# DLRM tower kernel: single pair buffer with staged low columns moved by DMA, six layer-1 chunks instead of eight, wider VectorE transposes and a two-bank PSUM evacuation on ScalarE

A Trainium2 kernel in raw Bass, reviewed for correctness before it was run.

## The reference

~~~python
import numpy as np
import jax
import jax.numpy as jnp
def _softmax(x, axis=-1):
    return jax.nn.softmax(x, axis=axis)
def _gelu(x):
    return jax.nn.gelu(x, approximate=True)
def _silu(x):
    return jax.nn.silu(x)
def _sigmoid(x):
    return jax.nn.sigmoid(x)
def _layernorm(x, axis=-1, eps=1e-05):
    m = jnp.mean(x, axis=axis, keepdims=True)
    v = jnp.var(x, axis=axis, keepdims=True)
    return (x - m) / jnp.sqrt(v + eps)
def _scatter_add(tgt, idx, src, axis=0):
    return tgt.at[idx].add(src)
def _segment_sum(src, seg, n):
    return jax.ops.segment_sum(src, seg, n)
kernel_name = 'mk_dlrm_tower_d1_rec_r8_85b26d'
def setup_inputs(seed: int=0):
    np.random.seed(seed)
    _w = jnp.asarray
    def _rec_inputs():
        import jax
        import jax.numpy as jnp
        _tk = jax.random.key(seed)
        dense_ctx = jax.random.normal(jax.random.fold_in(_tk, 190), (2048, 16), jnp.float32)
        ids = jnp.stack([jax.random.randint(jax.random.fold_in(_tk, 200 + f), (2048,), 0, v, jnp.int32) for f, v in enumerate([1250, 1250, 12500, 12500, 1000, 1250, 12500, 1000, 1000, 12500, 1250, 1250, 1250, 1000, 1250, 1250, 1000, 1250, 1000, 1250, 1250, 12500, 1250, 12500, 1250, 12500, 1250, 12500, 1250, 1000, 1000, 1000])], axis=1)
        tbl_0 = 0.05 * jax.random.normal(jax.random.fold_in(_tk, 500 + 0), (1250, 256), jnp.float32)
        tbl_1 = 0.05 * jax.random.normal(jax.random.fold_in(_tk, 500 + 1), (1250, 256), jnp.float32)
        tbl_2 = 0.05 * jax.random.normal(jax.random.fold_in(_tk, 500 + 2), (12500, 256), jnp.float32)
        tbl_3 = 0.05 * jax.random.normal(jax.random.fold_in(_tk, 500 + 3), (12500, 256), jnp.float32)
        tbl_4 = 0.05 * jax.random.normal(jax.random.fold_in(_tk, 500 + 4), (1000, 256), jnp.float32)
        tbl_5 = 0.05 * jax.random.normal(jax.random.fold_in(_tk, 500 + 5), (1250, 256), jnp.float32)
        tbl_6 = 0.05 * jax.random.normal(jax.random.fold_in(_tk, 500 + 6), (12500, 256), jnp.float32)
        tbl_7 = 0.05 * jax.random.normal(jax.random.fold_in(_tk, 500 + 7), (1000, 256), jnp.float32)
        tbl_8 = 0.05 * jax.random.normal(jax.random.fold_in(_tk, 500 + 8), (1000, 256), jnp.float32)
        tbl_9 = 0.05 * jax.random.normal(jax.random.fold_in(_tk, 500 + 9), (12500, 256), jnp.float32)
        tbl_10 = 0.05 * jax.random.normal(jax.random.fold_in(_tk, 500 + 10), (1250, 256), jnp.float32)
        tbl_11 = 0.05 * jax.random.normal(jax.random.fold_in(_tk, 500 + 11), (1250, 256), jnp.float32)
        tbl_12 = 0.05 * jax.random.normal(jax.random.fold_in(_tk, 500 + 12), (1250, 256), jnp.float32)
        tbl_13 = 0.05 * jax.random.normal(jax.random.fold_in(_tk, 500 + 13), (1000, 256), jnp.float32)
        tbl_14 = 0.05 * jax.random.normal(jax.random.fold_in(_tk, 500 + 14), (1250, 256), jnp.float32)
        tbl_15 = 0.05 * jax.random.normal(jax.random.fold_in(_tk, 500 + 15), (1250, 256), jnp.float32)
        tbl_16 = 0.05 * jax.random.normal(jax.random.fold_in(_tk, 500 + 16), (1000, 256), jnp.float32)
        tbl_17 = 0.05 * jax.random.normal(jax.random.fold_in(_tk, 500 + 17), (1250, 256), jnp.float32)
        tbl_18 = 0.05 * jax.random.normal(jax.random.fold_in(_tk, 500 + 18), (1000, 256), jnp.float32)
        tbl_19 = 0.05 * jax.random.normal(jax.random.fold_in(_tk, 500 + 19), (1250, 256), jnp.float32)
        tbl_20 = 0.05 * jax.random.normal(jax.random.fold_in(_tk, 500 + 20), (1250, 256), jnp.float32)
        tbl_21 = 0.05 * jax.random.normal(jax.random.fold_in(_tk, 500 + 21), (12500, 256), jnp.float32)
        tbl_22 = 0.05 * jax.random.normal(jax.random.fold_in(_tk, 500 + 22), (1250, 256), jnp.float32)
        tbl_23 = 0.05 * jax.random.normal(jax.random.fold_in(_tk, 500 + 23), (12500, 256), jnp.float32)
        tbl_24 = 0.05 * jax.random.normal(jax.random.fold_in(_tk, 500 + 24), (1250, 256), jnp.float32)
        tbl_25 = 0.05 * jax.random.normal(jax.random.fold_in(_tk, 500 + 25), (12500, 256), jnp.float32)
        tbl_26 = 0.05 * jax.random.normal(jax.random.fold_in(_tk, 500 + 26), (1250, 256), jnp.float32)
        tbl_27 = 0.05 * jax.random.normal(jax.random.fold_in(_tk, 500 + 27), (12500, 256), jnp.float32)
        tbl_28 = 0.05 * jax.random.normal(jax.random.fold_in(_tk, 500 + 28), (1250, 256), jnp.float32)
        tbl_29 = 0.05 * jax.random.normal(jax.random.fold_in(_tk, 500 + 29), (1000, 256), jnp.float32)
        tbl_30 = 0.05 * jax.random.normal(jax.random.fold_in(_tk, 500 + 30), (1000, 256), jnp.float32)
        tbl_31 = 0.05 * jax.random.normal(jax.random.fold_in(_tk, 500 + 31), (1000, 256), jnp.float32)
        _rk = jax.random.fold_in(_tk, 7)
        W_top1 = 0.0441942 * jax.random.normal(jax.random.fold_in(_tk, 801), (512, 512), jnp.float32)
        W_top2 = 0.0441942 * jax.random.normal(jax.random.fold_in(_tk, 802), (512, 256), jnp.float32)
        W_top3 = 0.0625 * jax.random.normal(jax.random.fold_in(_tk, 803), (256, 1), jnp.float32)
        b_top1 = jnp.zeros((512,), jnp.float32)
        b_top2 = jnp.zeros((256,), jnp.float32)
        return (dense_ctx, ids, tbl_0, tbl_1, tbl_2, tbl_3, tbl_4, tbl_5, tbl_6, tbl_7, tbl_8, tbl_9, tbl_10, tbl_11, tbl_12, tbl_13, tbl_14, tbl_15, tbl_16, tbl_17, tbl_18, tbl_19, tbl_20, tbl_21, tbl_22, tbl_23, tbl_24, tbl_25, tbl_26, tbl_27, tbl_28, tbl_29, tbl_30, tbl_31, W_top1, b_top1, W_top2, b_top2, W_top3)
    dense_ctx, ids, tbl_0, tbl_1, tbl_2, tbl_3, tbl_4, tbl_5, tbl_6, tbl_7, tbl_8, tbl_9, tbl_10, tbl_11, tbl_12, tbl_13, tbl_14, tbl_15, tbl_16, tbl_17, tbl_18, tbl_19, tbl_20, tbl_21, tbl_22, tbl_23, tbl_24, tbl_25, tbl_26, tbl_27, tbl_28, tbl_29, tbl_30, tbl_31, W_top1, b_top1, W_top2, b_top2, W_top3 = _rec_inputs()
    def _L0_rec_setup():
        import jax, jax.numpy as jnp
        import numpy as np
        B, N, D = (1024, 32, 256)
        key = jax.random.key(seed)
        x = jax.random.normal(key, (B, N, D), dtype=jnp.float32)
        return {'x': x}
    _L0_rec_all = _L0_rec_setup()
    _L0_rec_in = {k: v for k, v in _L0_rec_all.items() if k in ()}
    del _L0_rec_all
    return {'dense_ctx': dense_ctx, 'ids': ids, 'tbl_0': tbl_0, 'tbl_1': tbl_1, 'tbl_2': tbl_2, 'tbl_3': tbl_3, 'tbl_4': tbl_4, 'tbl_5': tbl_5, 'tbl_6': tbl_6, 'tbl_7': tbl_7, 'tbl_8': tbl_8, 'tbl_9': tbl_9, 'tbl_10': tbl_10, 'tbl_11': tbl_11, 'tbl_12': tbl_12, 'tbl_13': tbl_13, 'tbl_14': tbl_14, 'tbl_15': tbl_15, 'tbl_16': tbl_16, 'tbl_17': tbl_17, 'tbl_18': tbl_18, 'tbl_19': tbl_19, 'tbl_20': tbl_20, 'tbl_21': tbl_21, 'tbl_22': tbl_22, 'tbl_23': tbl_23, 'tbl_24': tbl_24, 'tbl_25': tbl_25, 'tbl_26': tbl_26, 'tbl_27': tbl_27, 'tbl_28': tbl_28, 'tbl_29': tbl_29, 'tbl_30': tbl_30, 'tbl_31': tbl_31, 'W_top1': W_top1, 'b_top1': b_top1, 'W_top2': W_top2, 'b_top2': b_top2, 'W_top3': W_top3}
def reference(dense_ctx, ids, tbl_0, tbl_1, tbl_2, tbl_3, tbl_4, tbl_5, tbl_6, tbl_7, tbl_8, tbl_9, tbl_10, tbl_11, tbl_12, tbl_13, tbl_14, tbl_15, tbl_16, tbl_17, tbl_18, tbl_19, tbl_20, tbl_21, tbl_22, tbl_23, tbl_24, tbl_25, tbl_26, tbl_27, tbl_28, tbl_29, tbl_30, tbl_31, W_top1, b_top1, W_top2, b_top2, W_top3):
    import jax
    import jax.numpy as jnp
    def _L0_rec_ref(x):
        import jax, jax.numpy as jnp
        import numpy as np
        B, N, D = (1024, 32, 256)
        b, n, d = x.shape
        iu, ju = jnp.triu_indices(n, k=1)
        dots = jnp.einsum('bnd,bmd->bnm', x, x)
        return dots[:, iu, ju]
    e = jnp.stack([tbl_0[ids[:, 0]], tbl_1[ids[:, 1]], tbl_2[ids[:, 2]], tbl_3[ids[:, 3]], tbl_4[ids[:, 4]], tbl_5[ids[:, 5]], tbl_6[ids[:, 6]], tbl_7[ids[:, 7]], tbl_8[ids[:, 8]], tbl_9[ids[:, 9]], tbl_10[ids[:, 10]], tbl_11[ids[:, 11]], tbl_12[ids[:, 12]], tbl_13[ids[:, 13]], tbl_14[ids[:, 14]], tbl_15[ids[:, 15]], tbl_16[ids[:, 16]], tbl_17[ids[:, 17]], tbl_18[ids[:, 18]], tbl_19[ids[:, 19]], tbl_20[ids[:, 20]], tbl_21[ids[:, 21]], tbl_22[ids[:, 22]], tbl_23[ids[:, 23]], tbl_24[ids[:, 24]], tbl_25[ids[:, 25]], tbl_26[ids[:, 26]], tbl_27[ids[:, 27]], tbl_28[ids[:, 28]], tbl_29[ids[:, 29]], tbl_30[ids[:, 30]], tbl_31[ids[:, 31]]], axis=1)
    z = _L0_rec_ref(e)
    z = z.reshape(z.shape[0], -1)
    h = jnp.concatenate([z, dense_ctx], axis=1)
    h = jnp.maximum(h @ W_top1 + b_top1, 0.0)
    h = jnp.maximum(h @ W_top2 + b_top2, 0.0)
    y = h @ W_top3
    return y
_drawn_inputs = setup_inputs
def setup_inputs(seed=0):
    import zlib
    import numpy as np
    out = dict(_drawn_inputs(seed))
    spreads = {'b_top1': (0.0, 0.1), 'b_top2': (0.0, 0.1)}
    factors = {}
    for name, (base, spread) in spreads.items():
        noise = np.random.default_rng([zlib.crc32(name.encode()), seed]).standard_normal(out[name].shape)
        drawn = base * np.exp(spread * noise) if base else spread * noise
        out[name] = jnp.asarray(drawn.astype(out[name].dtype))
    for name, factor in factors.items():
        out[name] = (out[name] * factor).astype(out[name].dtype)
    return out
~~~

## The kernel before

This version passed the check below.

~~~python
from contextlib import ExitStack
import concourse.bass as bass
from concourse import mybir
F32 = mybir.dt.float32
F32R = mybir.dt.float32r
I32 = mybir.dt.int32
U32 = mybir.dt.uint32
ALU = mybir.AluOpType
ACT = mybir.ActivationFunctionType
P = 128
def dlrm_tower(nc, dense_t, ids, last_ids, tables, w1, b1_t, w2, b2_t, w3_t, out):
    NB, NF = ids.shape
    D = tables[0].shape[1]
    ND = dense_t.shape[0]
    H1, H2 = w2.shape
    TILES = NB // P
    HALVES = D // P
    FPS = 4
    SUBS = NF // FPS
    QUADS = P // NF
    FILLS = 4
    GPF = P // QUADS // FILLS // 2
    KC = NF // QUADS
    M1C, M2C = H1 // P, H2 // P
    PICKS = last_ids.shape[0]
    V = tables[-1].shape[0]
    VC = 8
    VP = V // VC
    SQ = 32
    TURNS = SUBS - 1
    assert HALVES == 2 and NF == 32 and TILES % 2 == 0 and TILES >= 6
    assert GPF * P == 512 and 2 * FILLS == SUBS == 2 * M1C and VP * VC == V and VP <= P
    assert PICKS * D == 512 and all(t.shape[0] == V for t in tables[NF - PICKS:])
    with ExitStack() as ctx:
        def sb(name, shape, dt=F32):
            return ctx.enter_context(nc.sbuf_tensor(name, shape, dt))
        def pb(name, shape):
            return ctx.enter_context(nc.psum_tensor(name, shape, F32))
        def sem(name):
            return ctx.enter_context(nc.semaphore(name))
        index = [sb(f"index{p}", [P, NF], U32) for p in range(2)]
        rows = sb("rows", [P, NF, D])
        cols = [sb(f"cols{p}", [P, HALVES, P, NF]) for p in range(2)]
        pairs = [sb(f"pairs{p}", [P, KC, P]) for p in range(2)]
        hidden1 = sb("hidden1", [P, M1C, P])
        hidden2 = sb("hidden2", [P, M2C, P])
        score = [sb(f"score{p}", [P, 1]) for p in range(2)]
        w1_sb = sb("w1_sb", [P, KC, H1])
        w2_sb = sb("w2_sb", [P, M1C, H2])
        w3_sb = sb("w3_sb", [P, M2C])
        b1_sb = sb("b1_sb", [P, M1C])
        b2_sb = sb("b2_sb", [P, M2C])
        identity = sb("identity", [P, P])
        row_number = sb("row_number", [VP, VC])
        last_id = [sb(f"last_id{p}", [VP, PICKS, P], I32) for p in range(2)]
        one_hot = sb("one_hot", [VP, PICKS, VC, P], F32R)
        table_hi = sb("table_hi", [VP, PICKS, VC, D], F32R)
        table_lo = sb("table_lo", [VP, PICKS, VC, D], F32R)
        table_raw = cols[1][0:VP, 1, :, :].rearrange("p b f -> p (b f)")[:, 0:PICKS * VC * D]\
            .rearrange("p (t c d) -> p t c d", t=PICKS, c=VC)
        ps_turn = [[pb(f"ps_turn{c}{k}", [P, FPS, P]) for k in range(2)] for c in range(HALVES)]
        ps_gram = [pb(f"ps_gram{h}", [P, GPF, QUADS, NF - 1]) for h in range(2)]
        ps_l1 = pb("ps_l1", [P, M1C, P])
        ps_l23 = pb("ps_l23", [P, 512])
        index_loaded = [sem(f"index_loaded{p}") for p in range(2)]
        gathered = [sem(f"gathered{u}") for u in range(SUBS)]
        transposed = [sem(f"transposed{c}") for c in range(HALVES)]
        cols_ready = [sem(f"cols_ready{c}") for c in range(HALVES)]
        squares_ready = sem("squares_ready")
        gram_done = [sem(f"gram_done{h}") for h in range(2)]
        pairs_ready = [sem(f"pairs_ready{h}") for h in range(2)]
        dense_loaded = [sem(f"dense_loaded{p}") for p in range(2)]
        l1_done, l2_done, l3_done = sem("l1_done"), sem("l2_done"), sem("l3_done")
        hidden1_ready, hidden2_ready, score_ready = sem("hidden1_ready"), sem("hidden2_ready"), sem("score_ready")
        stored = [sem(f"stored{p}") for p in range(2)]
        gather_started = sem("gather_started")
        identity_zeroed, identity_ready = sem("identity_zeroed"), sem("identity_ready")
        w1_zeroed, pairs_zeroed = sem("w1_zeroed"), sem("pairs_zeroed")
        w1_loaded, w_loaded = sem("w1_loaded"), sem("w_loaded")
        table_loaded, hi_ready, table_ready = sem("table_loaded"), sem("hi_ready"), sem("table_ready")
        numbers_ready = sem("numbers_ready")
        last_id_loaded = [sem(f"last_id_loaded{p}") for p in range(2)]
        one_hot_ready, picked, picked_ready = sem("one_hot_ready"), sem("picked"), sem("picked_ready")
        block = ctx.enter_context(nc.Block())
        w1_loads = []
        for i in range(NF):
            first = i * (2 * NF - 1 - i) // 2
            for q in range(QUADS):
                c0 = max(0, i + 1 - KC * q)
                if c0 < KC:
                    w1_loads.append((NF * q + i, c0, first + KC * q + c0 - i - 1, KC - c0))
        N_PAIRS = NF * (NF - 1) // 2
        W1_TOTAL = 16 * (len(w1_loads) + 1)
        out_v = out.rearrange("(t p) o -> t p o", p=P)
        ids_v = ids.rearrange("(t p) f -> t p f", p=P)
        last_ids_v = last_ids.rearrange("f (t b) -> t f b", b=P)
        dense_v = dense_t.rearrange("d (t b) -> t d b", b=P)
        @block.sync
        def _(sp):
            def load_index(n, p):
                sp.dma_start(index[p][:, :], ids_v[n].bitcast(U32)).then_inc(index_loaded[p], 16)
            def load_last_id(n, p):
                sp.dma_start(last_id[p][:, :], last_ids_v[n].unsqueeze(0).broadcast_to([VP, PICKS, P])).then_inc(last_id_loaded[p], 16)
            def load_dense(n, p):
                sp.dma_start(pairs[p][0:ND, 0, :], dense_v[n]).then_inc(dense_loaded[p], 16)
            def store(n, p):
                sp.wait_ge(score_ready, n + 1)
                sp.dma_start(out_v[n], score[p][:, :]).then_inc(stored[p], 16)
            load_index(0, 0)
            load_index(1, 1)
            for t in range(PICKS):
                sp.dma_start(table_raw[:, t, :, :], tables[NF - PICKS + t].rearrange("(p c) d -> p c d", c=VC)
                             ).then_inc(table_loaded, 16)
            load_last_id(0, 0)
            load_last_id(1, 1)
            sp.dma_start(b1_sb[:, :], b1_t).then_inc(w_loaded, 16)
            sp.dma_start(b2_sb[:, :], b2_t).then_inc(w_loaded, 16)
            sp.dma_start(w3_sb[:, :], w3_t).then_inc(w_loaded, 16)
            sp.dma_start(w2_sb[:, :, :], w2.rearrange("(m p) n -> p m n", p=P)).then_inc(w_loaded, 16)
            sp.wait_ge(pairs_zeroed, 1)
            load_dense(0, 0)
            load_dense(1, 1)
            sp.wait_ge(w1_zeroed, 1)
            for part, c0, row, n in w1_loads:
                sp.dma_start(w1_sb[part:part + 1, c0:c0 + n, :],
                             w1[row:row + n, :].rearrange("(a c) n -> a c n", a=1)).then_inc(w1_loaded, 16)
            sp.dma_start(w1_sb[0:ND, 0, :], w1[N_PAIRS:N_PAIRS + ND, :]).then_inc(w1_loaded, 16)
            def refill_indices(n, p):
                sp.wait_ge(transposed[1], TURNS * (n - 1))
                sp.wait_ge(squares_ready, n - 1)
                load_index(n, p)
                sp.wait_ge(one_hot_ready, n - 1)
                load_last_id(n, p)
            def refill_dense(n, p):
                sp.wait_ge(l1_done, n - 1)
                load_dense(n, p)
            def step(n, p):
                refill_indices(n + 2, p)
                refill_dense(n, p)
                store(n - 2, p)
            refill_indices(2, 0)
            refill_indices(3, 1)
            with sp.Fori(1, TILES // 2 - 1) as i:
                step(2 * i, 0)
                step(2 * i + 1, 1)
            for n in (TILES - 2, TILES - 1):
                refill_dense(n, n % 2)
                store(n - 2, n % 2)
            store(TILES - 2, 0)
            store(TILES - 1, 1)
            for p in range(2):
                sp.wait_ge(stored[p], 16 * (TILES // 2))
        @block.gpsimd
        def _(pool):
            def gather(p, u):
                for field in range(FPS * u, min(FPS * (u + 1), NF - PICKS)):
                    pool.indirect_dma_start(
                        out=rows[:, field, :], out_offset=None, in_=tables[field],
                        in_offset=bass.IndirectOffsetOnAxis(ap=index[p][:, field:field + 1], axis=0),
                    ).then_inc(gathered[u], 16)
            def gather_tile(n, p, fresh=False):
                if not fresh:
                    pool.wait_ge(squares_ready, n)
                    pool.wait_ge(transposed[1], TURNS * (n - 1) + SUBS // 2 - 1)
                pool.wait_ge(index_loaded[p], 8 * (n - p) + 16)
                pool.sem_inc(gather_started, 1)
                for u in range(SUBS // 2):
                    gather(p, u)
                if not fresh:
                    pool.wait_ge(transposed[1], TURNS * n)
                    pool.sem_inc(gather_started, 1)
                for u in range(SUBS // 2, SUBS):
                    gather(p, u)
            pool.memset(identity[:, :], 0.0).then_inc(identity_zeroed, 1)
            pool.iota(row_number[:, :], [[1, VC]], base=0, channel_multiplier=VC,
                      allow_small_or_imprecise_dtypes=True).then_inc(numbers_ready, 1)
            pool.wait_ge(identity_zeroed, 1)
            pool.affine_select(out=identity[:, :], in_=identity[:, :], compare_op=ALU.not_equal, fill=1.0,
                               base=0, pattern=[[-1, P]], channel_multiplier=1).then_inc(identity_ready, 1)
            gather_tile(0, 0, fresh=True)
            gather_tile(1, 1)
            with pool.Fori(1, TILES // 2) as i:
                gather_tile(2 * i, 0)
                gather_tile(2 * i + 1, 1)
        @block.tensor
        def _(pe):
            def transposes(n, p, u, fresh=False):
                turn = u - 1
                gathers = min(FPS, NF - PICKS - FPS * u)
                pe.wait_ge(gathered[u], 16 * gathers * (n + 1))
                if u == SUBS - 1:
                    pe.wait_ge(picked_ready, n + 1)
                for c in range(HALVES):
                    if not fresh or turn >= 2:
                        pe.wait_ge(cols_ready[c], TURNS * n + turn - 1)
                    for f in range(FPS):
                        last = pe.transpose(ps_turn[c][(TURNS * p + turn) % 2][:, f, :],
                                            rows[:, FPS * u + f, c * P:(c + 1) * P], identity[:, :])
                    last.then_inc(transposed[c], 1)
            def pick(n, t, first=False):
                pe.wait_ge(one_hot_ready, n + 1)
                if first:
                    pe.wait_ge(table_ready, 1)
                for c in range(VC):
                    pe.matmul(ps_l23[:, t * D:(t + 1) * D], one_hot[:, t, c, :], table_hi[:, t, c, :],
                              start=(c == 0), stop=False)
                    last = pe.matmul(ps_l23[:, t * D:(t + 1) * D], one_hot[:, t, c, :], table_lo[:, t, c, :],
                                     start=False, stop=(c == VC - 1))
                if t == PICKS - 1:
                    last.then_inc(picked, 1)
            def gram(n, p, u, h, fresh=False):
                if u == 0 and h == 0:
                    for c in range(HALVES):
                        pe.wait_ge(cols_ready[c], TURNS * (n + 1))
                    pe.wait_ge(squares_ready, n + 1)
                if not fresh or u > 0:
                    pe.wait_ge(pairs_ready[h], FILLS * n + u)
                for g in range(GPF):
                    b = QUADS * (GPF * (2 * u + h) + g)
                    for c in range(HALVES):
                        last = pe.matmul(ps_gram[h][:, g, :, :], cols[p][:, c, b:b + QUADS, :],
                                         cols[p][:, c, b:b + QUADS, 1:NF], start=(c == 0), stop=(c == HALVES - 1))
                last.then_inc(gram_done[h], 1)
            def layer1(n, p, m, first=False):
                if m == 0:
                    for h in range(2):
                        pe.wait_ge(pairs_ready[h], FILLS * (n + 1))
                    pe.wait_ge(dense_loaded[p], 8 * (n - p) + 16)
                    if first:
                        pe.wait_ge(w1_loaded, W1_TOTAL)
                    else:
                        pe.wait_ge(hidden1_ready, n)
                for c in range(KC):
                    last = pe.matmul(ps_l1[:, m, :], w1_sb[:, c, m * P:(m + 1) * P], pairs[p][:, c, :],
                                     start=(c == 0), stop=(c == KC - 1))
                if m == M1C - 1:
                    last.then_inc(l1_done, 1)
            def layer2(n, first=False, n_is_last=False):
                pe.wait_ge(hidden1_ready, n + 1)
                if first:
                    pe.wait_ge(w_loaded, 64)
                if n_is_last:
                    pe.wait_ge(score_ready, n)
                else:
                    pe.wait_ge(picked_ready, n + 2)
                for m in range(M2C):
                    for c in range(M1C):
                        last = pe.matmul(ps_l23[:, m * P:(m + 1) * P], w2_sb[:, c, m * P:(m + 1) * P],
                                         hidden1[:, c, :], start=(c == 0), stop=(c == M1C - 1))
                last.then_inc(l2_done, 1)
            def layer3(n):
                pe.wait_ge(hidden2_ready, n + 1)
                for m in range(M2C):
                    last = pe.matmul(ps_l23[:, H2:H2 + 1], hidden2[:, m, :], w3_sb[:, m:m + 1],
                                     start=(m == 0), stop=(m == M2C - 1))
                last.then_inc(l3_done, 1)
            def step(n, p, fresh=False, mlp=True, first_mlp=False):
                for u in range(SUBS):
                    if u < FILLS:
                        for h in range(2):
                            gram(n, p, u, h, fresh)
                    else:
                        layer1(n, p, u - FILLS, fresh)
                    if mlp and u == 0:
                        layer2(n - 1, first_mlp)
                    if mlp and u == 1:
                        layer3(n - 1)
                    if FILLS <= u < FILLS + PICKS:
                        if mlp and u == FILLS:
                            pe.wait_ge(score_ready, n)
                        pick(n + 1, u - FILLS)
                    if u > 0:
                        transposes(n + 1, 1 - p, u)
            def last_step(n, p):
                for u in range(FILLS):
                    for h in range(2):
                        gram(n, p, u, h)
                layer2(n - 1)
                layer1(n, p, 0)
                layer3(n - 1)
                for m in range(1, M1C):
                    layer1(n, p, m)
                layer2(n, n_is_last=True)
                layer3(n)
            pe.wait_ge(identity_ready, 1)
            for t in range(PICKS):
                pick(0, t, first=True)
            for u in range(1, SUBS):
                transposes(0, 0, u, fresh=True)
            step(0, 0, fresh=True, mlp=False)
            step(1, 1, first_mlp=True)
            with pe.Fori(1, TILES // 2 - 1) as i:
                step(2 * i, 0)
                step(2 * i + 1, 1)
            step(TILES - 2, 0)
            last_step(TILES - 1, 1)
        def evacuate(copy, wait, c, n, p, u):
            turn = u - 1
            wait(transposed[c], TURNS * n + turn + 1)
            copy(cols[p][:, c, :, FPS * u:FPS * (u + 1)].rearrange("p b f -> p f b"),
                 ps_turn[c][(TURNS * p + turn) % 2][:, :, :]).then_inc(cols_ready[c], 1)
        def regroup(copy, wait, n, p, u, h):
            wait(gram_done[h], FILLS * n + u + 1)
            for q in range(QUADS):
                c0 = 1 if q == 0 else 0
                for j in range(QUADS):
                    b = QUADS * GPF * (2 * u + h) + j
                    last = copy(pairs[p][NF * q:NF * (q + 1), c0:KC, b:b + QUADS * (GPF - 1) + 1:QUADS]
                                .rearrange("p c g -> p g c"),
                                ps_gram[h][NF * j:NF * (j + 1), :, j, KC * q + c0 - 1:KC * (q + 1) - 1])
            last.then_inc(pairs_ready[h], 1)
        @block.scalar
        def _(act):
            def copy(dst, src):
                return act.copy(dst, src)
            def relu1(n, first=False):
                act.wait_ge(l1_done, n + 1)
                if first:
                    act.wait_ge(w_loaded, 64)
                for m in range(M1C):
                    last = act.activation(hidden1[:, m, :], ps_l1[:, m, :], ACT.Relu, bias=b1_sb[:, m:m + 1])
                last.then_inc(hidden1_ready, 1)
            def step(n, p, mlp=True, first_mlp=False):
                for u in range(SUBS):
                    if mlp and u == 0:
                        relu1(n - 1, first_mlp)
                    if u < FILLS:
                        regroup(copy, act.wait_ge, n, p, u, 1)
                    if u > 0:
                        evacuate(copy, act.wait_ge, 0, n + 1, 1 - p, u)
            act.wait_ge(pairs_zeroed, 1)
            for u in range(1, SUBS):
                evacuate(copy, act.wait_ge, 0, 0, 0, u)
            act.wait_ge(table_ready, 1)
            step(0, 0, mlp=False)
            step(1, 1, first_mlp=True)
            with act.Fori(1, TILES // 2 - 1) as i:
                step(2 * i, 0)
                step(2 * i + 1, 1)
            step(TILES - 2, 0)
            relu1(TILES - 2)
            for u in range(FILLS):
                regroup(copy, act.wait_ge, TILES - 1, 1, u, 1)
            relu1(TILES - 1)
        @block.vector
        def _(dve):
            def copy(dst, src):
                return dve.tensor_copy(dst, src)
            def make_one_hot(n, p):
                dve.wait_ge(last_id_loaded[p], 8 * (n - p) + 16)
                dve.tensor_tensor(one_hot[:, :, :, :], last_id[p][:, :, :].unsqueeze(2).broadcast_to([VP, PICKS, VC, P]),
                                  row_number[:, :].unsqueeze(1).unsqueeze(3).broadcast_to([VP, PICKS, VC, P]),
                                  ALU.is_equal).then_inc(one_hot_ready, 1)
            def take_picked(n):
                dve.wait_ge(picked, n + 1)
                dve.tensor_copy(rows[:, NF - PICKS:NF, :].rearrange("p f d -> p (f d)"),
                                ps_l23[:, 0:PICKS * D]).then_inc(picked_ready, 1)
            def squares(n, p, a):
                if a == 0:
                    dve.wait_ge(gathered[0], 16 * FPS * (n + 1))
                for r in range(P // SQ):
                    src = rows[SQ * a:SQ * (a + 1), 0:FPS, :].rearrange("p f (h r d) -> p f h r d", h=HALVES, d=SQ)
                    last = dve.transpose(cols[p][SQ * r:SQ * (r + 1), :, SQ * a:SQ * (a + 1), 0:FPS]
                                         .rearrange("p h b f -> p f h b"), src[:, :, :, r, :])
                if a == P // SQ - 1:
                    last.then_inc(squares_ready, 1)
            def relu2(n):
                dve.wait_ge(l2_done, n + 1)
                for m in range(M2C):
                    last = dve.tensor_scalar(hidden2[:, m, :], ps_l23[:, m * P:(m + 1) * P], b2_sb[:, m:m + 1],
                                             0.0, ALU.add, ALU.max)
                last.then_inc(hidden2_ready, 1)
            def take_score(n, p, fresh=False):
                dve.wait_ge(l3_done, n + 1)
                if not fresh:
                    dve.wait_ge(stored[p], 8 * (n - p))
                dve.tensor_copy(score[p][:, :], ps_l23[:, H2:H2 + 1]).then_inc(score_ready, 1)
            def step(n, p, mlp=True, fresh=False, one_hot_next=True):
                for u in range(SUBS):
                    if mlp and u == 1:
                        relu2(n - 1)
                    if mlp and u == 2:
                        take_score(n - 1, 1 - p, fresh)
                    if u < FILLS:
                        regroup(copy, dve.wait_ge, n, p, u, 0)
                    if u == FILLS + PICKS:
                        take_picked(n + 1)
                        if one_hot_next:
                            make_one_hot(n + 2, p)
                    if u > 0:
                        evacuate(copy, dve.wait_ge, 1, n + 1, 1 - p, u)
                    if 1 <= u <= P // SQ:
                        squares(n + 1, 1 - p, u - 1)
            for p in range(2):
                last = dve.memset(pairs[p][0:NF, 0, :], 0.0)
            last.then_inc(pairs_zeroed, 1)
            dve.memset(w1_sb[:, :, :], 0.0).then_inc(w1_zeroed, 1)
            dve.wait_ge(numbers_ready, 1)
            make_one_hot(0, 0)
            dve.wait_ge(table_loaded, 16 * PICKS)
            dve.tensor_copy(table_hi[:, :, :, :], table_raw).then_inc(hi_ready, 1)
            dve.wait_ge(hi_ready, 1)
            dve.tensor_tensor(table_lo[:, :, :, :], table_raw, table_hi[:, :, :, :], ALU.subtract
                              ).then_inc(table_ready, 1)
            take_picked(0)
            make_one_hot(1, 1)
            for u in range(1, SUBS):
                evacuate(copy, dve.wait_ge, 1, 0, 0, u)
                if u <= P // SQ:
                    squares(0, 0, u - 1)
            dve.wait_ge(w_loaded, 64)
            step(0, 0, mlp=False)
            step(1, 1, fresh=True)
            step(2, 0, fresh=True)
            step(3, 1)
            with dve.Fori(2, TILES // 2 - 1) as i:
                step(2 * i, 0)
                step(2 * i + 1, 1)
            step(TILES - 2, 0, one_hot_next=False)
            for u in range(FILLS):
                regroup(copy, dve.wait_ge, TILES - 1, 1, u, 0)
            relu2(TILES - 2)
            take_score(TILES - 2, 0)
            relu2(TILES - 1)
            take_score(TILES - 1, 1)
N_FIELDS = 32
N_PICKED = 2
def kernel(**inputs):
    import numpy as np
    import concourse.bacc as bacc
    from concourse.bass_utils import run_bass_kernel_spmd
    nc = bacc.Bacc("TRN2", target_bir_lowering=False, num_devices=1)
    arrays = {}
    def dram(name, a):
        a = np.ascontiguousarray(a)
        arrays[f"in_{name}"] = a
        return nc.dram_tensor(f"in_{name}", a.shape, mybir.dt.from_np(a.dtype), kind="ExternalInput").ap()
    dense_t = dram("dense_t", np.asarray(inputs["dense_ctx"]).T)
    ids = dram("ids", inputs["ids"])
    last_ids = dram("last_ids", np.asarray(inputs["ids"])[:, N_FIELDS - N_PICKED:].T)
    tables = [dram(f"tbl_{f}", inputs[f"tbl_{f}"]) for f in range(N_FIELDS)]
    w1, w2 = dram("W_top1", inputs["W_top1"]), dram("W_top2", inputs["W_top2"])
    b1_t, b2_t, w3_t = (dram(n, np.asarray(inputs[n]).reshape(-1, P).T) for n in ("b_top1", "b_top2", "W_top3"))
    out = nc.dram_tensor("scores", (ids.shape[0], 1), F32, kind="ExternalOutput").ap()
    dlrm_tower(nc, dense_t, ids, last_ids, tables, w1, b1_t, w2, b2_t, w3_t, out)
    result = run_bass_kernel_spmd(nc, [arrays], core_ids=[0])
    return result.results[0]["scores"]
~~~

## The change

The change packs the upper-triangle products tighter, so layer 1 contracts six 128-row chunks instead of eight. Columns k = 1..7 are staged in seven extra slots, and two SBUF-to-SBUF DMAs move them into partitions 16..31, which the first quadrant leaves free beside the dense features. VectorE transposes the first eight fields in 32x32 blocks, TensorE transposes the other 24 in six turns, and ScalarE evacuates both halves of a turn with one copy. `pairs` becomes a single buffer, and the SP queue's refills, moves and stores are re-sequenced around it.

~~~diff
--- before.py
+++ after.py
@@ -19,16 +19,22 @@
     SUBS = NF // FPS
     QUADS = P // NF
     FILLS = 4
     GPF = P // QUADS // FILLS // 2
-    KC = NF // QUADS
+    KS = 8
+    KC = (NF - KS) // QUADS
+    STAGED = KS - 1
     M1C, M2C = H1 // P, H2 // P
     PICKS = last_ids.shape[0]
     V = tables[-1].shape[0]
     VC = 8
     VP = V // VC
     SQ = 32
-    TURNS = SUBS - 1
+    SQUARES = (P // SQ) ** 2
+    SQF = 8
+    FIRST = SQF // FPS
+    TURNS = SUBS - FIRST
+    assert TURNS % 2 == 0 and TURNS == FILLS + 2 and ND == 2 * KS == P // QUADS // 2
     assert HALVES == 2 and NF == 32 and TILES % 2 == 0 and TILES >= 6
     assert GPF * P == 512 and 2 * FILLS == SUBS == 2 * M1C and VP * VC == V and VP <= P
     assert PICKS * D == 512 and all(t.shape[0] == V for t in tables[NF - PICKS:])
     with ExitStack() as ctx:
@@ -40,9 +46,9 @@
             return ctx.enter_context(nc.semaphore(name))
         index = [sb(f"index{p}", [P, NF], U32) for p in range(2)]
         rows = sb("rows", [P, NF, D])
         cols = [sb(f"cols{p}", [P, HALVES, P, NF]) for p in range(2)]
-        pairs = [sb(f"pairs{p}", [P, KC, P]) for p in range(2)]
+        pairs = sb("pairs", [P, STAGED + KC, P])
         hidden1 = sb("hidden1", [P, M1C, P])
         hidden2 = sb("hidden2", [P, M2C, P])
         score = [sb(f"score{p}", [P, 1]) for p in range(2)]
         w1_sb = sb("w1_sb", [P, KC, H1])
@@ -57,20 +63,20 @@
         table_hi = sb("table_hi", [VP, PICKS, VC, D], F32R)
         table_lo = sb("table_lo", [VP, PICKS, VC, D], F32R)
         table_raw = cols[1][0:VP, 1, :, :].rearrange("p b f -> p (b f)")[:, 0:PICKS * VC * D]\
             .rearrange("p (t c d) -> p t c d", t=PICKS, c=VC)
-        ps_turn = [[pb(f"ps_turn{c}{k}", [P, FPS, P]) for k in range(2)] for c in range(HALVES)]
+        ps_turn = [pb(f"ps_turn{k}", [P, HALVES, FPS, P]) for k in range(2)]
         ps_gram = [pb(f"ps_gram{h}", [P, GPF, QUADS, NF - 1]) for h in range(2)]
         ps_l1 = pb("ps_l1", [P, M1C, P])
         ps_l23 = pb("ps_l23", [P, 512])
         index_loaded = [sem(f"index_loaded{p}") for p in range(2)]
         gathered = [sem(f"gathered{u}") for u in range(SUBS)]
-        transposed = [sem(f"transposed{c}") for c in range(HALVES)]
-        cols_ready = [sem(f"cols_ready{c}") for c in range(HALVES)]
+        transposed = sem("transposed")
+        cols_ready = sem("cols_ready")
         squares_ready = sem("squares_ready")
         gram_done = [sem(f"gram_done{h}") for h in range(2)]
         pairs_ready = [sem(f"pairs_ready{h}") for h in range(2)]
-        dense_loaded = [sem(f"dense_loaded{p}") for p in range(2)]
+        dense_loaded, moved = sem("dense_loaded"), sem("moved")
         l1_done, l2_done, l3_done = sem("l1_done"), sem("l2_done"), sem("l3_done")
         hidden1_ready, hidden2_ready, score_ready = sem("hidden1_ready"), sem("hidden2_ready"), sem("score_ready")
         stored = [sem(f"stored{p}") for p in range(2)]
         gather_started = sem("gather_started")
@@ -84,12 +90,13 @@
         block = ctx.enter_context(nc.Block())
         w1_loads = []
         for i in range(NF):
             first = i * (2 * NF - 1 - i) // 2
-            for q in range(QUADS):
-                c0 = max(0, i + 1 - KC * q)
-                if c0 < KC:
-                    w1_loads.append((NF * q + i, c0, first + KC * q + c0 - i - 1, KC - c0))
+            for part, k0, slot0, n in ([(NF // 2 + i, 1, 2, 4), (NF // 2 + KS + i, 5, 3, 3)] +
+                                       [(NF * q + i, KS + KC * q, 0, KC) for q in range(QUADS)]):
+                skip = max(0, i + 1 - k0)
+                if skip < n:
+                    w1_loads.append((part, slot0 + skip, first + k0 + skip - i - 1, n - skip))
         N_PAIRS = NF * (NF - 1) // 2
         W1_TOTAL = 16 * (len(w1_loads) + 1)
         out_v = out.rearrange("(t p) o -> t p o", p=P)
         ids_v = ids.rearrange("(t p) f -> t p f", p=P)
@@ -100,10 +107,16 @@
             def load_index(n, p):
                 sp.dma_start(index[p][:, :], ids_v[n].bitcast(U32)).then_inc(index_loaded[p], 16)
             def load_last_id(n, p):
                 sp.dma_start(last_id[p][:, :], last_ids_v[n].unsqueeze(0).broadcast_to([VP, PICKS, P])).then_inc(last_id_loaded[p], 16)
-            def load_dense(n, p):
-                sp.dma_start(pairs[p][0:ND, 0, :], dense_v[n]).then_inc(dense_loaded[p], 16)
+            def load_dense(n):
+                sp.dma_start(pairs[NF // 2:NF, STAGED, :], dense_v[n]).then_inc(dense_loaded, 16)
+            def move_pairs(n):
+                for h in range(2):
+                    sp.wait_ge(pairs_ready[h], FILLS * (n + 1))
+                for part, k0, chunk0, n_k in ((NF // 2, 1, 2, 4), (NF // 2 + KS, 5, 3, 3)):
+                    sp.dma_start(pairs[part:part + KS, STAGED + chunk0:STAGED + chunk0 + n_k, :],
+                                 pairs[0:KS, k0 - 1:k0 - 1 + n_k, :]).then_inc(moved, 16)
             def store(n, p):
                 sp.wait_ge(score_ready, n + 1)
                 sp.dma_start(out_v[n], score[p][:, :]).then_inc(stored[p], 16)
             load_index(0, 0)
@@ -117,36 +130,39 @@
             sp.dma_start(b2_sb[:, :], b2_t).then_inc(w_loaded, 16)
             sp.dma_start(w3_sb[:, :], w3_t).then_inc(w_loaded, 16)
             sp.dma_start(w2_sb[:, :, :], w2.rearrange("(m p) n -> p m n", p=P)).then_inc(w_loaded, 16)
             sp.wait_ge(pairs_zeroed, 1)
-            load_dense(0, 0)
-            load_dense(1, 1)
+            load_dense(0)
             sp.wait_ge(w1_zeroed, 1)
             for part, c0, row, n in w1_loads:
                 sp.dma_start(w1_sb[part:part + 1, c0:c0 + n, :],
                              w1[row:row + n, :].rearrange("(a c) n -> a c n", a=1)).then_inc(w1_loaded, 16)
-            sp.dma_start(w1_sb[0:ND, 0, :], w1[N_PAIRS:N_PAIRS + ND, :]).then_inc(w1_loaded, 16)
+            sp.dma_start(w1_sb[NF // 2:NF, 0, :], w1[N_PAIRS:N_PAIRS + ND, :]).then_inc(w1_loaded, 16)
             def refill_indices(n, p):
-                sp.wait_ge(transposed[1], TURNS * (n - 1))
+                sp.wait_ge(transposed, TURNS * (n - 1))
                 sp.wait_ge(squares_ready, n - 1)
                 load_index(n, p)
                 sp.wait_ge(one_hot_ready, n - 1)
                 load_last_id(n, p)
-            def refill_dense(n, p):
-                sp.wait_ge(l1_done, n - 1)
-                load_dense(n, p)
-            def step(n, p):
-                refill_indices(n + 2, p)
-                refill_dense(n, p)
-                store(n - 2, p)
+            def step(n, p, refill=True, store_last=True):
+                if store_last:
+                    store(n - 2, p)
+                move_pairs(n)
+                sp.wait_ge(l1_done, n + 1)
+                load_dense(n + 1)
+                if refill:
+                    refill_indices(n + 3, 1 - p)
             refill_indices(2, 0)
-            refill_indices(3, 1)
-            with sp.Fori(1, TILES // 2 - 1) as i:
+            step(0, 0, store_last=False)
+            step(1, 1, store_last=False)
+            with sp.Fori(1, TILES // 2 - 2) as i:
                 step(2 * i, 0)
                 step(2 * i + 1, 1)
-            for n in (TILES - 2, TILES - 1):
-                refill_dense(n, n % 2)
-                store(n - 2, n % 2)
+            step(TILES - 4, 0)
+            step(TILES - 3, 1, refill=False)
+            step(TILES - 2, 0, refill=False)
+            store(TILES - 3, 1)
+            move_pairs(TILES - 1)
             store(TILES - 2, 0)
             store(TILES - 1, 1)
             for p in range(2):
                 sp.wait_ge(stored[p], 16 * (TILES // 2))
@@ -160,15 +176,15 @@
                     ).then_inc(gathered[u], 16)
             def gather_tile(n, p, fresh=False):
                 if not fresh:
                     pool.wait_ge(squares_ready, n)
-                    pool.wait_ge(transposed[1], TURNS * (n - 1) + SUBS // 2 - 1)
+                    pool.wait_ge(transposed, TURNS * (n - 1) + SUBS // 2 - FIRST)
                 pool.wait_ge(index_loaded[p], 8 * (n - p) + 16)
                 pool.sem_inc(gather_started, 1)
                 for u in range(SUBS // 2):
                     gather(p, u)
                 if not fresh:
-                    pool.wait_ge(transposed[1], TURNS * n)
+                    pool.wait_ge(transposed, TURNS * n)
                     pool.sem_inc(gather_started, 1)
                 for u in range(SUBS // 2, SUBS):
                     gather(p, u)
             pool.memset(identity[:, :], 0.0).then_inc(identity_zeroed, 1)
@@ -183,21 +199,21 @@
                 gather_tile(2 * i, 0)
                 gather_tile(2 * i + 1, 1)
         @block.tensor
         def _(pe):
-            def transposes(n, p, u, fresh=False):
-                turn = u - 1
+            def transposes(n, u, fresh=False):
+                turn = u - FIRST
                 gathers = min(FPS, NF - PICKS - FPS * u)
                 pe.wait_ge(gathered[u], 16 * gathers * (n + 1))
                 if u == SUBS - 1:
                     pe.wait_ge(picked_ready, n + 1)
+                if not fresh or turn >= 2:
+                    pe.wait_ge(cols_ready, TURNS * n + turn - 1)
                 for c in range(HALVES):
-                    if not fresh or turn >= 2:
-                        pe.wait_ge(cols_ready[c], TURNS * n + turn - 1)
                     for f in range(FPS):
-                        last = pe.transpose(ps_turn[c][(TURNS * p + turn) % 2][:, f, :],
+                        last = pe.transpose(ps_turn[turn % 2][:, c, f, :],
                                             rows[:, FPS * u + f, c * P:(c + 1) * P], identity[:, :])
-                    last.then_inc(transposed[c], 1)
+                last.then_inc(transposed, 1)
             def pick(n, t, first=False):
                 pe.wait_ge(one_hot_ready, n + 1)
                 if first:
                     pe.wait_ge(table_ready, 1)
@@ -209,10 +225,9 @@
                 if t == PICKS - 1:
                     last.then_inc(picked, 1)
             def gram(n, p, u, h, fresh=False):
                 if u == 0 and h == 0:
-                    for c in range(HALVES):
-                        pe.wait_ge(cols_ready[c], TURNS * (n + 1))
+                    pe.wait_ge(cols_ready, TURNS * (n + 1))
                     pe.wait_ge(squares_ready, n + 1)
                 if not fresh or u > 0:
                     pe.wait_ge(pairs_ready[h], FILLS * n + u)
                 for g in range(GPF):
@@ -220,19 +235,21 @@
                     for c in range(HALVES):
                         last = pe.matmul(ps_gram[h][:, g, :, :], cols[p][:, c, b:b + QUADS, :],
                                          cols[p][:, c, b:b + QUADS, 1:NF], start=(c == 0), stop=(c == HALVES - 1))
                 last.then_inc(gram_done[h], 1)
-            def layer1(n, p, m, first=False):
+            def layer1(n, m, first=False):
                 if m == 0:
                     for h in range(2):
                         pe.wait_ge(pairs_ready[h], FILLS * (n + 1))
-                    pe.wait_ge(dense_loaded[p], 8 * (n - p) + 16)
+                    pe.wait_ge(dense_loaded, 16 * (n + 1))
                     if first:
                         pe.wait_ge(w1_loaded, W1_TOTAL)
                     else:
                         pe.wait_ge(hidden1_ready, n)
                 for c in range(KC):
-                    last = pe.matmul(ps_l1[:, m, :], w1_sb[:, c, m * P:(m + 1) * P], pairs[p][:, c, :],
+                    if m == 0 and c == 2:
+                        pe.wait_ge(moved, 32 * (n + 1))
+                    last = pe.matmul(ps_l1[:, m, :], w1_sb[:, c, m * P:(m + 1) * P], pairs[:, STAGED + c, :],
                                      start=(c == 0), stop=(c == KC - 1))
                 if m == M1C - 1:
                     last.then_inc(l1_done, 1)
             def layer2(n, first=False, n_is_last=False):
@@ -253,62 +270,59 @@
                 for m in range(M2C):
                     last = pe.matmul(ps_l23[:, H2:H2 + 1], hidden2[:, m, :], w3_sb[:, m:m + 1],
                                      start=(m == 0), stop=(m == M2C - 1))
                 last.then_inc(l3_done, 1)
-            def step(n, p, fresh=False, mlp=True, first_mlp=False):
-                for u in range(SUBS):
-                    if u < FILLS:
-                        for h in range(2):
-                            gram(n, p, u, h, fresh)
-                    else:
-                        layer1(n, p, u - FILLS, fresh)
+            def step(n, p, fresh=False, mlp=True, first_mlp=False, next_is_last=False):
+                for u in range(FILLS):
+                    for h in range(2):
+                        gram(n, p, u, h, fresh)
+                    transposes(n + 1, FIRST + u)
                     if mlp and u == 0:
                         layer2(n - 1, first_mlp)
                     if mlp and u == 1:
                         layer3(n - 1)
-                    if FILLS <= u < FILLS + PICKS:
-                        if mlp and u == FILLS:
-                            pe.wait_ge(score_ready, n)
-                        pick(n + 1, u - FILLS)
-                    if u > 0:
-                        transposes(n + 1, 1 - p, u)
+                if mlp:
+                    pe.wait_ge(score_ready, n)
+                for t in range(PICKS):
+                    pick(n + 1, t)
+                for m in range(M1C):
+                    layer1(n, m, fresh)
+                    if m < 2 and not (next_is_last and m == 1):
+                        transposes(n + 1, SUBS - 2 + m)
+                if next_is_last:
+                    transposes(n + 1, SUBS - 1)
             def last_step(n, p):
                 for u in range(FILLS):
                     for h in range(2):
                         gram(n, p, u, h)
                 layer2(n - 1)
-                layer1(n, p, 0)
+                layer1(n, 0)
                 layer3(n - 1)
                 for m in range(1, M1C):
-                    layer1(n, p, m)
+                    layer1(n, m)
                 layer2(n, n_is_last=True)
                 layer3(n)
             pe.wait_ge(identity_ready, 1)
             for t in range(PICKS):
                 pick(0, t, first=True)
-            for u in range(1, SUBS):
-                transposes(0, 0, u, fresh=True)
+            for u in range(FIRST, SUBS):
+                transposes(0, u, fresh=True)
             step(0, 0, fresh=True, mlp=False)
             step(1, 1, first_mlp=True)
             with pe.Fori(1, TILES // 2 - 1) as i:
                 step(2 * i, 0)
                 step(2 * i + 1, 1)
-            step(TILES - 2, 0)
+            step(TILES - 2, 0, next_is_last=True)
             last_step(TILES - 1, 1)
-        def evacuate(copy, wait, c, n, p, u):
-            turn = u - 1
-            wait(transposed[c], TURNS * n + turn + 1)
-            copy(cols[p][:, c, :, FPS * u:FPS * (u + 1)].rearrange("p b f -> p f b"),
-                 ps_turn[c][(TURNS * p + turn) % 2][:, :, :]).then_inc(cols_ready[c], 1)
-        def regroup(copy, wait, n, p, u, h):
+        def regroup(copy, wait, n, u, h):
             wait(gram_done[h], FILLS * n + u + 1)
             for q in range(QUADS):
-                c0 = 1 if q == 0 else 0
+                rows_i, s0 = (NF // 2, 0) if q == 0 else (NF, STAGED)
                 for j in range(QUADS):
                     b = QUADS * GPF * (2 * u + h) + j
-                    last = copy(pairs[p][NF * q:NF * (q + 1), c0:KC, b:b + QUADS * (GPF - 1) + 1:QUADS]
+                    last = copy(pairs[NF * q:NF * q + rows_i, s0:STAGED + KC, b:b + QUADS * (GPF - 1) + 1:QUADS]
                                 .rearrange("p c g -> p g c"),
-                                ps_gram[h][NF * j:NF * (j + 1), :, j, KC * q + c0 - 1:KC * (q + 1) - 1])
+                                ps_gram[h][NF * j:NF * j + rows_i, :, j, s0 + KC * q:STAGED + KC * (q + 1)])
             last.then_inc(pairs_ready[h], 1)
         @block.scalar
         def _(act):
             def copy(dst, src):
@@ -319,29 +333,39 @@
                     act.wait_ge(w_loaded, 64)
                 for m in range(M1C):
                     last = act.activation(hidden1[:, m, :], ps_l1[:, m, :], ACT.Relu, bias=b1_sb[:, m:m + 1])
                 last.then_inc(hidden1_ready, 1)
+            def evacuate(n, p, u):
+                turn = u - FIRST
+                act.wait_ge(transposed, TURNS * n + turn + 1)
+                act.copy(cols[p][:, :, :, FPS * u:FPS * (u + 1)].rearrange("p c b f -> p c f b"),
+                         ps_turn[turn % 2][:, :, :, :]).then_inc(cols_ready, 1)
             def step(n, p, mlp=True, first_mlp=False):
-                for u in range(SUBS):
-                    if mlp and u == 0:
-                        relu1(n - 1, first_mlp)
-                    if u < FILLS:
-                        regroup(copy, act.wait_ge, n, p, u, 1)
-                    if u > 0:
-                        evacuate(copy, act.wait_ge, 0, n + 1, 1 - p, u)
+                if mlp:
+                    relu1(n - 1, first_mlp)
+                for u in range(FILLS):
+                    regroup(copy, act.wait_ge, n, u, 1)
+                    evacuate(n + 1, 1 - p, FIRST + u)
+                for u in range(FIRST + FILLS, SUBS):
+                    evacuate(n + 1, 1 - p, u)
+            for u in range(FIRST, SUBS):
+                evacuate(0, 0, u)
+            act.wait_ge(table_ready, 1)
             act.wait_ge(pairs_zeroed, 1)
-            for u in range(1, SUBS):
-                evacuate(copy, act.wait_ge, 0, 0, 0, u)
-            act.wait_ge(table_ready, 1)
             step(0, 0, mlp=False)
             step(1, 1, first_mlp=True)
             with act.Fori(1, TILES // 2 - 1) as i:
                 step(2 * i, 0)
                 step(2 * i + 1, 1)
-            step(TILES - 2, 0)
+            relu1(TILES - 3)
+            for u in range(FILLS):
+                regroup(copy, act.wait_ge, TILES - 2, u, 1)
+                evacuate(TILES - 1, 1, FIRST + u)
+            evacuate(TILES - 1, 1, SUBS - 2)
             relu1(TILES - 2)
+            evacuate(TILES - 1, 1, SUBS - 1)
             for u in range(FILLS):
-                regroup(copy, act.wait_ge, TILES - 1, 1, u, 1)
+                regroup(copy, act.wait_ge, TILES - 1, u, 1)
             relu1(TILES - 1)
         @block.vector
         def _(dve):
             def copy(dst, src):
@@ -354,17 +378,19 @@
             def take_picked(n):
                 dve.wait_ge(picked, n + 1)
                 dve.tensor_copy(rows[:, NF - PICKS:NF, :].rearrange("p f d -> p (f d)"),
                                 ps_l23[:, 0:PICKS * D]).then_inc(picked_ready, 1)
-            def squares(n, p, a):
-                if a == 0:
-                    dve.wait_ge(gathered[0], 16 * FPS * (n + 1))
-                for r in range(P // SQ):
-                    src = rows[SQ * a:SQ * (a + 1), 0:FPS, :].rearrange("p f (h r d) -> p f h r d", h=HALVES, d=SQ)
-                    last = dve.transpose(cols[p][SQ * r:SQ * (r + 1), :, SQ * a:SQ * (a + 1), 0:FPS]
+            def squares(n, p, first, last):
+                if first == 0:
+                    for u in range(FIRST):
+                        dve.wait_ge(gathered[u], 16 * FPS * (n + 1))
+                for s in range(first, last):
+                    a, r = s // (P // SQ), s % (P // SQ)
+                    src = rows[SQ * a:SQ * (a + 1), 0:SQF, :].rearrange("p f (h r d) -> p f h r d", h=HALVES, d=SQ)
+                    done = dve.transpose(cols[p][SQ * r:SQ * (r + 1), :, SQ * a:SQ * (a + 1), 0:SQF]
                                          .rearrange("p h b f -> p f h b"), src[:, :, :, r, :])
-                if a == P // SQ - 1:
-                    last.then_inc(squares_ready, 1)
+                if last == SQUARES:
+                    done.then_inc(squares_ready, 1)
             def relu2(n):
                 dve.wait_ge(l2_done, n + 1)
                 for m in range(M2C):
                     last = dve.tensor_scalar(hidden2[:, m, :], ps_l23[:, m * P:(m + 1) * P], b2_sb[:, m:m + 1],
@@ -375,26 +401,20 @@
                 if not fresh:
                     dve.wait_ge(stored[p], 8 * (n - p))
                 dve.tensor_copy(score[p][:, :], ps_l23[:, H2:H2 + 1]).then_inc(score_ready, 1)
             def step(n, p, mlp=True, fresh=False, one_hot_next=True):
-                for u in range(SUBS):
+                for u in range(FILLS):
+                    regroup(copy, dve.wait_ge, n, u, 0)
                     if mlp and u == 1:
                         relu2(n - 1)
                     if mlp and u == 2:
                         take_score(n - 1, 1 - p, fresh)
-                    if u < FILLS:
-                        regroup(copy, dve.wait_ge, n, p, u, 0)
-                    if u == FILLS + PICKS:
-                        take_picked(n + 1)
-                        if one_hot_next:
-                            make_one_hot(n + 2, p)
-                    if u > 0:
-                        evacuate(copy, dve.wait_ge, 1, n + 1, 1 - p, u)
-                    if 1 <= u <= P // SQ:
-                        squares(n + 1, 1 - p, u - 1)
-            for p in range(2):
-                last = dve.memset(pairs[p][0:NF, 0, :], 0.0)
-            last.then_inc(pairs_zeroed, 1)
+                    squares(n + 1, 1 - p, 3 * u, 3 * (u + 1))
+                squares(n + 1, 1 - p, 3 * FILLS, SQUARES)
+                take_picked(n + 1)
+                if one_hot_next:
+                    make_one_hot(n + 2, p)
+            dve.memset(pairs[0:NF, STAGED:STAGED + KC, :], 0.0).then_inc(pairs_zeroed, 1)
             dve.memset(w1_sb[:, :, :], 0.0).then_inc(w1_zeroed, 1)
             dve.wait_ge(numbers_ready, 1)
             make_one_hot(0, 0)
             dve.wait_ge(table_loaded, 16 * PICKS)
@@ -403,12 +423,9 @@
             dve.tensor_tensor(table_lo[:, :, :, :], table_raw, table_hi[:, :, :, :], ALU.subtract
                               ).then_inc(table_ready, 1)
             take_picked(0)
             make_one_hot(1, 1)
-            for u in range(1, SUBS):
-                evacuate(copy, dve.wait_ge, 1, 0, 0, u)
-                if u <= P // SQ:
-                    squares(0, 0, u - 1)
+            squares(0, 0, 0, SQUARES)
             dve.wait_ge(w_loaded, 64)
             step(0, 0, mlp=False)
             step(1, 1, fresh=True)
             step(2, 0, fresh=True)
@@ -417,9 +434,9 @@
                 step(2 * i, 0)
                 step(2 * i + 1, 1)
             step(TILES - 2, 0, one_hot_next=False)
             for u in range(FILLS):
-                regroup(copy, dve.wait_ge, TILES - 1, 1, u, 0)
+                regroup(copy, dve.wait_ge, TILES - 1, u, 0)
             relu2(TILES - 2)
             take_score(TILES - 2, 0)
             relu2(TILES - 1)
             take_score(TILES - 1, 1)
~~~

## The check

The check is the build for the chip, then a run in the instruction-level simulator with its race detector on. The run must end, and the outputs must be finite and agree with the reference within bounds. The ways it can end:

A. it passes
B. a data race: two accesses to the same memory (SBUF, PSUM or DRAM) that nothing orders, a PSUM bank conflict among them
C. a semaphore race: a wait that different increments can meet, or an increment or clear that is not ordered with a wait and can change what the wait sees
D. deadlock or hang: instructions wait on each other for ever, whether the build finds the cycle, the simulator stops, or the run times out
E. NaN or inf turns up in an output or on the way
F. wrong values: finite, but they differ from the reference by more than the check allows
G. a read of memory that was never written or still holds another tile's data, or an access out of bounds
H. the build refuses the kernel: no space, an operand or instruction that the hardware rules do not allow, or a check of the builder such as low-precision accumulation
I. the chip stops the program with an error

## The review, before the run

Constants: TILES=16, KC=6, STAGED=7, FIRST=2, TURNS=6, SQUARES=16. The new assertions hold.

**`pairs`, now single-buffered.** This is the riskiest part.
- `regroup(n+1)` overwrites what `layer1(n)` and the move of tile n read. It waits for `gram_done`, and TensorE issues `gram(n+1)` only after all of `layer1(n)`. That layer passed `pe.wait_ge(moved, 32 * (n + 1))`, so both hazards are ordered.
- `move_pairs(n)` waits for both `pairs_ready[h]` at 4(n+1), so all staged batches are written. Its targets, partitions 16..31 of slots 9..12, were last read by `layer1(n-1)`, which precedes `gram(n)`.
- Chunks 0 and 1 run before the `moved` wait and read only slots 7 and 8, which the move never writes.
- `load_dense(n+1)` waits for `l1_done` at n+1. It writes partitions 16..31, while `regroup` for q=0 writes only 0..15.
- The memset of slots 7..12 now overlaps later copies. ScalarE waits for `pairs_zeroed`. VectorE's own copy follows through `squares_ready`, TensorE and `gram_done`. SP waits for `pairs_zeroed` before any DMA into the buffer.

**Layout.**
- For q=0, source columns 0..12 are k=1..13, and 16 rows suffice because i ≤ 12.
- For q≥1 the columns are k=8+6q..13+6q, ending at index 31 exactly.
- The moves take k=1..4 to partitions 16..23, chunks 2..5, and k=5..7 to partitions 24..31, chunks 3..5. `w1_loads` uses the same (part, slot, k0) triples, and its row `first + k0 + skip - i - 1` is right.
- There are 4+7+13+19+25+31=99 pair loads, so W1_TOTAL is 1600, matching what is issued.
- Dense weights and features share partitions 16..31 of chunk 0. Unused cells are zero or finite products against zero weights, so no NaN enters.

**PSUM.**
- Each `ps_turn` buffer takes two banks, and the total is unchanged. Each transpose output stays inside one bank.
- Turn t waits for `cols_ready` at 6n+t-1, which is the evacuation of turn t-2. TURNS is even, so parity carries across tiles.
- ScalarE is the only reader.
- `ps_l23` keeps its `picked_ready` and `score_ready` guards, and `ps_l1` keeps `hidden1_ready`.

**`rows` and `cols`.**
- The gather's first half waits for `squares_ready` ≥ n (fields 0..7) and `transposed` ≥ 6(n-1)+2 (fields 8..15). The second half waits for 6n.
- `squares` waits for both `gathered[0]` and `gathered[1]`.
- `squares(n+1)` and the evacuations of n+1 follow a `regroup(n,0)`, hence all of `gram(n-1)`.
- `table_raw` in `cols[1]` is protected by `table_ready` on ScalarE and, on VectorE, by the wait for `picked` in `take_picked(0)`, which TensorE raises after its own wait for `table_ready`.

**SP trips.**
- Steps 0, 1, loop 2..11, then 12, 13, 14. Dense loads cover 0..15. Index refills cover 2, then 3..15, with the last in step 12.
- Stores are 0..12 inside the steps, then 13, 14, 15.
- `dense_loaded` has one DMA in flight. `moved` has two per tile, and only the full sum is awaited.

**Cycles.**
- `layer1(n)` needs SP at `move_pairs(n)`. Before that, SP waits for `score_ready` ≥ n-1 and, through `refill_indices(n+2)`, `transposed` ≥ 6(n+1). Both are met in step n-1 of the other engines.
- `make_one_hot(n+2)` needs the refill issued in SP step n-1.
- TensorE's `layer3` follows `gram` u=1, and VectorE's `relu2` follows its regroup u=1, so they agree.
- In the tail, ScalarE runs `relu1(14)` before evacuating turn 5 of tile 15. TensorE matches this with `next_is_last`, and that transpose needs `cols_ready` ≥ 94, which holds. Without it, neither engine's order would change in the loop, where `relu1` follows both evacuations.

**Build.** Copies have three free dimensions. Compute operands start on partitions 0/32/64/96, and only DMAs use 16 or 24. SBUF fits. The arithmetic precision is as before.

**Least trust.** The ScalarE copy that reads two PSUM banks in one instruction. The Trainium skill's page "Advanced Engine Details and Errata" says trn2 allows an instruction to read several banks. Next is the memset's overlap with the VectorE copies, which rests on the in-order completion that the earlier version already relied on.

Chances: A 87%, B 4%, C 1%, D 2%, E 0.5%, F 2%, G 1%, H 2%, I 0.5%.

Forecast: A

## The result

The version passed the check.

## Why

The check passed, so no race or hang, and no value outside the check's bounds, appeared in the simulated run. No earlier try and no run with a part left out is shown. The reasons below are therefore read from the code, and every "slip" is not run.

**Single `pairs` buffer.** The new regroup of tile n+1 must not overwrite what `layer1(n)` and the move of tile n still read.
- `regroup` starts with `wait(gram_done[h], FILLS * n + u + 1)`, and TensorE issues `gram(n+1)` only after all of `layer1(n)`.
- That layer contains `pe.wait_ge(moved, 32 * (n + 1))`, so both SBUF-to-SBUF DMAs have landed by then.
- The wait sits at `c == 2`, the first chunk the moves write (partitions 16..23, slots 9..12). Placed at `c == 3`, chunk 2 could have been read while its k = 1 rows were still arriving.

**Partitions 16..31.** `load_dense(n+1)` waits for `l1_done` at n+1 and then may run beside `regroup(n+1)`.
- They do not meet, because for q = 0 `rows_i` is `NF // 2` and the copy stops at partition 15.
- With 32 rows there, the copies and the dense load would have written the same bytes with nothing ordering the two.
- The moves write slots 9..12 and read slots 0..6, and the dense load writes slot 7, so those are disjoint as well.

**Layout.** For q = 0, source columns 0..12 are k = 1..13. For q ≥ 1 they start at k = 8 + 6q, and the last quadrant ends exactly at k = 31, which is column 30, the last of the 31.
- `w1_loads` repeats the moves' starting points: (16+i, k 1, slot 2) and (24+i, k 5, slot 3).
- The pair loads number 4+7+13+19+25+31 = 99. With the dense rows, `W1_TOTAL` is 1600, which is what SP issues.
- A `slot0` one too small in `w1_loads` would have paired products with other weights and given finite wrong scores.

**PSUM turns.** `ps_turn[turn % 2]` ignores the tile parity, which is right only because `TURNS`, here 6, is even. The code asserts `TURNS % 2 == 0`.
- The wait `TURNS * n + turn - 1` on `cols_ready` covers the evacuation two turns earlier, across tile edges too.
- With seven turns, as before, and no such assertion, turn 0 would have reused the buffer of the turn just before it while that could still be unread.

**Wider squares.** `squares` reads eight fields and waits for both `gathered[0]` and `gathered[1]`.
- The refill of those fields waits for `squares_ready`. Fields 8..15 wait for two turns of the previous tile.
- Waiting for `gathered[0]` alone would have let fields 4..7 be read before their gather landed.

**Queue order.** SP's `step(n)` places `move_pairs(n)` after `store(n - 2)` and after the previous step's refill. Those need only work from other engines' step n-1 or earlier. In the tail, the store order 13, move 15, 14, 15 keeps `layer1(15)` from waiting on scores that depend on it. Had `store(14)` come before `move_pairs(15)`, SP would have waited for a score that TensorE computes in `layer3(14)`. `last_step` issues `layer3(14)` after `layer1(15, 0)`, which waits for that move.

The evidence does not separate these reasons from one another, and it says nothing about speed.

## On a chip

A pass in the simulator shows no execution on silicon, and no chip run is shown. ScalarE now reads two PSUM banks in one copy, which the Trainium skill's "Advanced Engine Details and Errata" says trn2 permits. The skill's "PSUM — Partial Sum Buffer" says a clash within one bank and quadrant is an error rather than a stall, so for `ps_turn` chip safety rests on the `transposed` and `cols_ready` waits read in the code.

## The review in hindsight

The forecast was right. What decided it was following the single `pairs` buffer through TensorE's program order: `regroup(n+1)` behind `gram(n+1)`, behind `layer1(n)`, behind the `moved` wait. The review also checked that chunks 0 and 1, which run before that wait, lie outside the moved slots. Counting 99 pair loads and matching the (part, slot, k0) triples closed the layout question.

Two places are thin. The paragraph on cycles ends with "Without it, neither engine's order would change in the loop, where `relu1` follows both evacuations", which does not say what `next_is_last` is for. Worked out, turn 5 of tile 15 depends on earlier evacuations, the gathers and `picked_ready`, and never on `relu1(14)`, so either placement makes progress. The flag moves that transpose behind layer 1, matching ScalarE's order.

The tail of SP was checked for counts ("Stores are 0..12 inside the steps, then 13, 14, 15") but not for position. The placement of `move_pairs(TILES - 1)` before `store(TILES - 2, 0)` is what avoids a cycle with `last_step`, and the review never names it.

## What to carry to other kernels

When a double buffer becomes single, look for each writer for a chain of waits from every earlier access to the same bytes, including any DMA that reads the buffer, and check that partial reads before a late wait stay outside what that wait guards. When an index drops a parity term, check that the count it cycles over is even. In a hand-unrolled tail, check the order of waits on each queue as well as the totals, since one store placed before a load that others need can close a cycle.
